# A change to a kernel

A Trainium2 kernel in Tile. Each change is traced through the code before it is run; then its result is given, and at the end why.

## The inputs

The reference program's inputs, by name, type and shape:

~~~text
x: float32 [2, 1024, 256]
ctx_1024: float32 [2, 77, 256]
fside_1x16xSxS2_0: float32 [1, 16, 1024, 77]
mask_Bx1x1xS2_ff0: float32 [2, 1, 1, 77]
L0_attn_Wq: float32 [256, 256]
L0_attn_Wk: float32 [256, 256]
L0_attn_Wv: float32 [256, 256]
L0_attn_Wff: float32 [256, 256]
L0_attn_bff: float32 [256]
L0_xattn_Wq: float32 [256, 1024]
L0_xattn_Wk: float32 [256, 1024]
L0_xattn_Wv: float32 [256, 1024]
L0_xattn_Wo: float32 [1024, 256]
L0_xattn_bo: float32 [256]
L0_ffn_ln_g: float32 [256]
L0_ffn_ln_b: float32 [256]
L0_ffn_attn_w: float32 [256, 256]
L0_ffn_attn_b: float32 [256]
L0_ffn_gate_w: float32 [256, 8]
L0_ffn_w1: float32 [8, 256, 1024]
L0_ffn_b1: float32 [8, 1024]
L0_ffn_w2: float32 [8, 1024, 256]
L0_ffn_b2: float32 [8, 256]
L0_ffn_next_w: float32 [256, 256]
L0_ffn_next_b: float32 [256]
L1_attn_adj_rows: int32 [32768]
L1_attn_adj_cols: int32 [32768]
L1_attn_adj_vals: float32 [32768]
L1_attn_wq: float32 [256, 64]
L1_attn_wk: float32 [256, 64]
L1_attn_wv_w: float32 [256, 256]
L1_attn_wv_b: float32 [256]
L1_attn_qkv_w: float32 [256, 1536]
L1_attn_out_w: float32 [512, 256]
L1_attn_out_b: float32 [256]
L1_attn_conv_w: float32 [8, 1, 33, 1]
L1_xattn_Wq: float32 [256, 1024]
L1_xattn_Wk: float32 [256, 1024]
L1_xattn_Wv: float32 [256, 1024]
L1_xattn_Wo: float32 [1024, 256]
L1_ffn_Wg: float32 [8, 256, 256]
L1_ffn_Wu: float32 [8, 256, 256]
L1_ffn_Wd: float32 [8, 256, 256]
L1_ffn_Wr: float32 [256, 8]
L1_ffn_temperature: float32 [1]
~~~

## The kernel

This version passes the check below. Parts that the changes do not touch are left out, as marked.

~~~python
import math
from contextlib import ExitStack
import concourse.bass as bass
import concourse.tile as tile
from concourse import bass_isa, mybir
from concourse._compat import with_exitstack
from concourse.masks import make_identity
F32 = mybir.dt.float32
F32R = mybir.dt.float32r
BF16 = mybir.dt.bfloat16
I32 = mybir.dt.int32
AF = mybir.ActivationFunctionType
ALU = mybir.AluOpType
AX = mybir.AxisListType
P = 128
B = 2
S = 1024
D = 256
NB = S // P
NT = B * NB
KV = 77
EPS = 1e-5
@with_exitstack
def decoder(ctx: ExitStack, tc: tile.TileContext, a: dict, out: bass.AP):
    nc = tc.nc
    V, SC, G, PE = nc.vector, nc.scalar, nc.gpsimd, nc.tensor
    const = ctx.enter_context(tc.tile_pool(name="const", bufs=1))
    small = ctx.enter_context(tc.tile_pool(name="small", bufs=2))
    xp = ctx.enter_context(tc.tile_pool(name="x", bufs=1))
    dram = ctx.enter_context(tc.tile_pool(name="scratch", bufs=1, space=bass.MemoryType.DRAM))
    pool = {}
    def open_pools(st, w=5, xt=4):
# ... lines 33 to 38 stand in the diff
        return pool["ps"].tile([P, 1024], F32, tag="big", name=name, bufs=3)
    def acc(name):
        return pool["ps"].tile([P, 512], F32, tag="acc", name=name, bufs=2)
# ... lines 42 to 47 stand in the diff
        t = pool["w"].tile([P, 2048], F32, tag="w", name=name)
        t = t[:, : c * n].rearrange("p (c n) -> p c n", c=c)
        nc.sync.dma_start(t, src.rearrange("(c p) n -> p c n", p=P))
        return t
    def load(name, src, pool=None, dtype=F32):
        t = (pool or const).tile(list(src.shape), dtype, tag=name, name=name, bufs=1)
        nc.sync.dma_start(t, src)
        return t
    def load_rows(name, src, pool=None):
        t = (pool or const).tile([P, src.shape[1]], F32, tag=name, name=name, bufs=1)
        nc.sync.dma_start(t, src.to_broadcast([P, src.shape[1]]))
        return t
    turn = [0]
    def evac(dst, src, scale=None, eng=None):
        if eng is None:
            turn[0] ^= 1
            eng = "s" if turn[0] else "v"
        if eng == "s":
            if scale is None:
                SC.copy(dst, src)
            else:
                SC.activation(dst, src, AF.Copy, scale=scale)
        elif scale is None:
            V.tensor_copy(dst, src)
        else:
            V.tensor_scalar_mul(dst, src, scale)
    def mm(o, lhsT, rhs, first=True, last=True):
        PE.matmul(o, lhsT=lhsT, rhs=rhs, start=first, stop=last)
    def mm3(o, l, r, first=True, last=True):
        mm(o, l[0], r[0], first, False)
        mm(o, l[0], r[1], False, False)
        mm(o, l[1], r[0], False, last)
    def cut(t, *idx):
        return t[0][idx], t[1][idx]
    def parts(pool, shape, tag, bufs=None):
        return tuple(
            pool.tile(shape, F32R, tag=tag + e, name=tag + e, bufs=bufs) for e in ("_hi", "_lo")
        )
    def bc(t, shape):
        return t.unsqueeze(2).to_broadcast(shape)
    ident = const.tile([P, P], F32, name="ident")
# ... lines 89 to 91 left out
    for t in range(NT):
        xt = xall[:, t, :]
        (nc.sync if t % 2 == 0 else nc.gpsimd).dma_start(xt, a["x"][t * P : (t + 1) * P, :])
        x.append(xt)
    def transposed(tiles, tag, pool, post=None):
        r = pool.tile([P, 2, S], F32, tag=tag, name=tag)
        for n in range(2):
            p = big("tr")
            p3 = p.rearrange("p (c n) -> p c n", c=2)
# ... lines 101 to 110 left out
    def transposed2(tiles, dst):
        for n in range(4):
            p = acc("tr")
            p3 = p.rearrange("p (c n) -> p c n", c=2)
# ... lines 115 to 122 left out
    def turn_tiles(tiles, dst):
        p = misc("tr")
        p3 = p.rearrange("p (c n) -> p c n", c=2)
        for i in range(2):
            for c in range(2):
                PE.transpose(p3[:, c, i * P : (i + 1) * P], tiles[i][:, c * P : (c + 1) * P], ident)
        split_psum(dst, p3)
    def split(dst, src):
        V.tensor_copy(dst[0], src)
        G.tensor_tensor(dst[1], src, dst[0], op=ALU.subtract)
    def split_psum(dst, src, scale=1.0):
        if scale == 1.0:
            SC.copy(dst[0], src)
            V.tensor_tensor(dst[1], src, dst[0], op=ALU.subtract)
        else:
            SC.activation(dst[0], src, AF.Copy, scale=scale)
            V.scalar_tensor_tensor(
                dst[1], src, scale, dst[0].bitcast(F32), op0=ALU.mult, op1=ALU.subtract
            )
    def x_transposed():
        return [transposed(x[b * NB : (b + 1) * NB], "xT", pool["xT"]) for b in range(B)]
# ... lines 144 to 148 left out
            st = small.tile([P, 6], F32, tag="st", name="st", bufs=4)
# ... lines 150 to 161 left out
    def add_rows(row):
        for t in range(NT):
            G.tensor_tensor(x[t], x[t], row, op=ALU.add)
# ... lines 165 to 176 left out
    def project_heads(name, w, cols, xT, pool, scale=None, bufs=2, add=None):
# ... lines 178 to 188 left out
        V.tensor_reduce(minus_max, s, axis=AX.X, op=ALU.max, negate=True)
# ... lines 190 to 201 left out
                pt = pool.tile([P, 2, 512], F32, tag="pt", name="pt", bufs=3)
                SC.activation(pt.rearrange("p i n -> p (i n)"), st, AF.Exp)
                flush()
                def values(o=o, pt=pt, s=s, ch=ch):
                    for i in range(2):
                        j = 2 * s + i
                        mm(o[: v(j).shape[1], :], v(j), pt[:, i, :], j == 0, j == NB - 1)
                    if s == NB // 2 - 1:
                        finish(o, ch)
# ... lines 211 to 213 left out
        after = None
# ... lines 215 to 234 left out
        for qt in range(NB):
            PE.transpose(p[:, qt * P : (qt + 1) * P], nm[:, qt, :], ident)
        return p
    def self_attention():
        HD = 16
        with ExitStack() as st:
# ... lines 241 to 252 left out
            zero = pp.tile([2, S], F32, name="zero", bufs=1)
# ... lines 254 to 330 left out
                nm = pp.tile([P, 32], F32, tag="nm", name="nm")
# ... lines 332 to 344 left out
            def values(b, g, i):
                q, k, v = qs[i], ks[i], vs[b]
                before = None
                acc_ = None
                def product(ch, kt, es):
# ... lines 350 to 354 left out
                    if kt == NB - 1:
# ... lines 356 to 360 left out
                        p4 = p.rearrange("p (t s e) -> p t s e", t=4, s=4)
# ... lines 362 to 371 left out
                for ch in range(2):
                    for kt in range(NB):
                        es = []
# ... lines 375 to 383 left out
                        before = (ch, kt, es)
                product(*before)
            def finish(b):
                oT = parts(pp, [P, 2, S], "xT", 1)
# ... lines 388 to 417 left out
            for i, (b, g) in enumerate(groups):
                if i == 0:
                    for _ in side:
                        pass
                    add_rows(bff)
                    stacks(1, *groups[1])
                nxt = maxima((i + 1) % 2) if i + 1 < len(groups) else iter(())
                for n, _ in enumerate(values(b, g, i % 2)):
# ... lines 426 to 428 left out
                        next(side, None)
                for _ in nxt:
                    pass
                if i + 2 < len(groups):
                    stacks(i % 2, *groups[i + 2])
                if i == 3:
# ... lines 435 to 504 stand in the diff
                V.tensor_tensor(
                    dst4, src, bias[:, hs, :].rearrange("p (k h) j -> p k h j", k=2), op=ALU.add
                )
# ... lines 508 to 594 stand in the diff
                cols = slice(u * 256, (u + 1) * 256)
                raw = pp.tile([P, 4, 2, 256], F32, tag="raw", name="raw", bufs=1)
                for k, n in enumerate(("Wq", "Wk", "Wv")):
                    nc.sync.dma_start(
                        raw[:, k, :, :], a["L0_xattn_" + n][:, cols].rearrange("(c p) n -> p c n", p=P)
                    )
                nc.sync.dma_start(raw[:, 3, :, :], a["L0_xattn_Wo"][cols, :].rearrange("(c p) n -> p c n", p=P))
                wt = parts(pp, [P, 3, 2, 256], "wt", 1)
                wo = parts(pp, [P, 2, 256], "wo", 2)
                for k in range(3):
                    split(cut(wt, slice(None), k), raw[:, k, :, :])
                split(wo, raw[:, 3, :, :])
                yield
                v = pp.tile([P, NB, 256], F32, tag="v", name="v")
                for j in range(4):
                    p = misc("v")
                    for i in range(2):
                        for c in range(2):
                            mm3(
# ... lines 614 to 659 left out
            scale = 0.125
            ready = {}
            def prepare():
                for b in range(B):
# ... lines 664 to 666 left out
                    for u in range(4):
# ... lines 668 to 670 left out
                        wt, wo, v = r
# ... lines 672 to 684 left out
            def scores(i):
                b, r, ch, qt, h = units[i]
                qa, ka, kl, wo, v = need((b, r))
                if (b, r, ch) not in chunks:
                    chunks[b, r, ch] = (
                        small.tile([P, 2, 2], F32, tag="z", name="z", bufs=4),
                        pp.tile([P, 2, NB, QW], F32, tag="pT", name="pT"),
                    )
                z, pT = chunks[b, r, ch]
                qs = slice(ch * QW + qt * P, ch * QW + (qt + 1) * P)
                mine = slice(h * 64, h * 64 + 64)
                s = pool["ps"].tile([P, S], F32, tag="s", name="s", bufs=2)
                for n in range(2):
                    ns = slice(n * 512, (n + 1) * 512)
                    mm(s[:, ns], qa[h][:, qs], ka[h][:, ns], True, False)
                for n in range(2):
                    ns = slice(n * 512, (n + 1) * 512)
                    mm(s[:, ns], qa[h][mine, qs], kl[mine, ns], False, True)
                nm = small.tile([P, 1], F32, tag="nm", name="nm", bufs=4)
                V.tensor_reduce(nm, s, axis=AX.X, op=ALU.max, negate=True)
                e = pp.tile([P, S], F32, tag="e", name="e", bufs=3)
                SC.activation(e, s, AF.Exp, bias=nm, accum_out=z[:, qt, h : h + 1])
                return e
# ... lines 708 to 711 left out
                    t = pool["ps"].tile([P, 4, P], F32, tag="t", name="t", bufs=2)
# ... lines 713 to 723 left out
                o = pool["ps"].tile([P, 512], F32, tag="o", name="o", bufs=1)
# ... lines 725 to 740 left out
                of = pp.tile([P, QW], F32, tag="of", name="of")
# ... lines 742 to 777 left out
    def positional_experts():
        E, FC = 8, 8
        with ExitStack() as st:
# ... lines 781 to 792 left out
            xT = x_transposed()
            xa = p3.tile([P, 2, B, S], F32, tag="xa", name="xa", bufs=1)
# ... lines 795 to 829 left out
            def hidden(e):
# ... lines 831 to 833 left out
                for g in range(2):
                    p = big("h")
                    p4 = p.rearrange("p (f b n) -> p f b n", f=4, b=B)
                    for i in range(4):
# ... lines 838 to 846 left out
                        SC.activation(
# ... lines 848 to 850 left out
                            bias=b1[:, e * FC + f : e * FC + f + 1],
                        )
                return e, h, w2
            def result(e, h, w2):
                y = p3.tile([P, 2, B, P], F32, tag="y", name="y")
                p = acc("y")
                p4 = p.rearrange("p (d b n) -> p d b n", d=2, b=B)
# ... lines 858 to 866 left out
                for dc in range(2):
                    V.tensor_scalar_add(
                        y[:, dc, :, :], p4[:, dc, :, :], b2[:, e * 2 + dc : e * 2 + dc + 1]
                    )
                for b in range(B):
                    t = b * NB + e
                    q = acc("nx")
                    for c in range(2):
                        mm(q[:, :D], y[:, c, b, :], nw[:, c, :], c == 0, c == 1)
                    g = p3.tile([P, D], F32, tag="g", name="g", bufs=3)
                    V.tensor_tensor(g, q[:, :D], nb, op=ALU.add)
                    SC.activation(g, g, AF.Gelu)
                    V.tensor_tensor(x[t], x[t], g, op=ALU.add)
            before = None
            for e in range(E):
                now = hidden(e)
                if before is not None:
                    result(*before)
# ... lines 885 to 923 stand in the diff
                band = load("band", a["L1_attn_band"], pn)
                xm = pn.tile([P, 2, B, LM], F32, name="xm", bufs=1)
                for b in range(B):
                    V.tensor_reduce(
                        xm[:, :, b, :],
                        xT[b].rearrange("p c (m l) -> p c m l", l=S // LM),
                        axis=AX.X,
                        op=ALU.add,
                    )
                qbd = []
                for b in range(B):
                    q = pn.tile([P, NP, P], F32, tag=f"qbd{b}", name=f"qbd{b}", bufs=1)
                    G.memset(q, 0.0)
                    qbd.append(q)
                kbd = pn.tile([P, NP, P], F32, name="kbd", bufs=1)
                G.memset(kbd, 0.0)
                kl = pn.tile([P, NP, B, LM], F32, name="kl", bufs=1)
                pq, pk = acc("ql"), acc("kl")
# ... lines 942 to 970 left out
                p3 = p.rearrange("p (g m) -> p g m", m=LM)
# ... lines 972 to 974 left out
                s8 = small.tile([P, 16], F32, tag="sm", name="s8")
# ... lines 976 to 1064 left out
                    t = small.tile([P, 16], F32, tag="sm", name="t1")
# ... lines 1066 to 1076 left out
                def landmarks_on_tokens(pr, k):
# ... lines 1078 to 1080 left out
                    nm = small.tile([P, 1], F32, tag="nm", name="nm3", bufs=4)
                    tot = small.tile([P, 4], F32, tag="tot", name="tot3", bufs=3)
# ... lines 1083 to 1101 left out
                for pr in range(NP):
                    cols = slice(pr * P, (pr + 1) * P)
# ... lines 1104 to 1114 left out
                for pr in range(NP):
# ... lines 1116 to 1120 left out
                    parts = []
# ... lines 1122 to 1143 left out
            pb = st.enter_context(tc.tile_pool(name="enc", bufs=2))
# ... lines 1145 to 1151 left out
            for i in range(NB):
                p = acc("xg")
                for pr in range(NP):
                    mm(p[:, :D], outT[:, pr, i * P : (i + 1) * P], wo[:, pr, :], pr == 0, pr == NP - 1)
                V.tensor_tensor(enc[:, 1, i, :], p[:, :D], ob, op=ALU.add)
                V.tensor_tensor(enc[:, 0, i, :], enc[:, 1, i, :], x[i], op=ALU.add)
                G.tensor_tensor(enc[:, 1, i, :], enc[:, 1, i, :], x[NB + i], op=ALU.add)
            encT = transposed([enc[:, 0, i, :] for i in range(NB)], "xT", pool["xT"])
            p = big("qk")
# ... lines 1161 to 1164 left out
                        wqk[:, c, :],
                        encT[:, c, n * 512 : (n + 1) * 512],
                        c == 0,
                        c == 1,
                    )
            qd = pb.tile([64, S], F32, name="qd", bufs=1)
# ... lines 1171 to 1184 stand in the diff
                    p = acc("val")
# ... lines 1186 to 1231 stand in the diff
            SC.activation(al, al, AF.Exp, bias=r2)
            V.tensor_reduce(r3, al, axis=AX.X, op=ALU.add)
            G.partition_all_reduce(r4, r3, P, bass_isa.ReduceOp.add)
            V.reciprocal(r4, r4)
            V.tensor_scalar_mul(al, al, r4)
            V.tensor_scalar_mul(nal, al, -1.0)
            for b in range(B):
                for i in range(NB):
                    t = b * NB + i
                    w = pb.tile([P, D], F32, tag="wei", name="wei")
                    y = pb.tile([P, D], F32, tag="y", name="y")
                    SC.activation(w, val[:, b, i, :], AF.Sigmoid, scale=nal[:, i : i + 1])
                    SC.activation(w, w, AF.Square)
                    V.scalar_tensor_tensor(
                        y, val[:, b, i, :], al[:, i : i + 1], enc[:, b, i, :], op0=ALU.mult, op1=ALU.subtract
                    )
                    V.tensor_tensor(y, y, w, op=ALU.mult)
# ... lines 1249 to 1291 stand in the diff
        E = 8
        C = 1.0 / math.e
        LO = 0.5 - math.log(4.0 / 3.0)
        HI = 0.5
        with ExitStack() as st:
            open_pools(st)
            p6 = st.enter_context(tc.tile_pool(name="re", bufs=2))
            wr = p6.tile([P, 2, E], F32, name="wr", bufs=1)
            nc.sync.dma_start(wr, a["L1_ffn_Wr"].rearrange("(c p) n -> p c n", p=P))
            tmp = load_rows("tmp", a["L1_ffn_temperature"], p6)
            xT = [parts(p6, [P, 2, S], f"xT{b}", bufs=1) for b in range(B)]
            for b in range(B):
                transposed2(x[b * NB : (b + 1) * NB], xT[b])
            wr2 = parts(p6, [P, 2, E], "wr2", bufs=1)
            V.tensor_copy(wr2[0], wr)
            V.tensor_tensor(wr2[1], wr, wr2[0], op=ALU.subtract)
            def e3(name):
                return p6.tile([P, NT, E], F32, name=name, tag=name, bufs=1)
            def e2(name):
# ... lines 1311 to 1338 left out
            G.iota(
                down_, pattern=[[-1, E]], base=E, channel_multiplier=0, allow_small_or_imprecise_dtypes=True
# ... lines 1341 to 1397 left out
            def back(e, wt, n, h2):
                for i in range(4):
                    t = n * 4 + i
                    p = bank("eo")
                    for ic in range(2):
                        mm3(
                            p[:, :D],
                            cut(h2, slice(None), ic, slice(i * P, (i + 1) * P)),
                            cut(wt, slice(None), 2, ic),
# ... lines 1407 to 1409 left out
                    V.scalar_tensor_tensor(
                        x[t], p[:, :D], w[:, t, e : e + 1], x[t], op0=ALU.mult, op1=ALU.add
# ... lines 1412 to 1414 left out
            before = None
            for e in range(E):
                wt = weights(e)
                for n in range(4):
                    now = front(e, wt, n)
                    if before is not None:
                        back(*before)
# ... lines 1422 to 1431 stand in the diff
def _layout(i):
    import numpy as np
    def by_partition(v):
        return v.reshape(-1, P).T
    conv = i["L1_attn_conv_w"].reshape(8, 33)
    band = np.zeros((P, 8, 160), conv.dtype)
    for p in range(P):
        band[p, :, p : p + 33] = conv[:, ::-1]
    r = {
        "x": i["x"].reshape(B * S, D),
# ... lines 1442 to 1447 stand in the diff
        "L0_attn_WffT": i["L0_attn_Wff"].T,
        "L0_attn_bff": i["L0_attn_bff"].reshape(1, D),
        "L0_xattn_bo": i["L0_xattn_bo"].reshape(1, D),
        "L0_xattn_bo2": by_partition(i["L0_xattn_bo"]),
        "L0_ffn_ln_g": by_partition(i["L0_ffn_ln_g"]),
        "L0_ffn_ln_b": by_partition(i["L0_ffn_ln_b"]),
# ... lines 1454 to 1456 left out
        "L0_ffn_next_b": i["L0_ffn_next_b"].reshape(1, D),
        "L1_attn_adj_rows": i["L1_attn_adj_rows"].reshape(P, 256),
        "L1_attn_adj_cols": i["L1_attn_adj_cols"].reshape(P, 256),
        "L1_attn_adj_vals": i["L1_attn_adj_vals"].reshape(P, 256),
        "L1_attn_wqk": np.concatenate([i["L1_attn_wq"], i["L1_attn_wk"]], axis=1),
        "L1_attn_wv_b": i["L1_attn_wv_b"].reshape(1, D),
        "L1_attn_out_b": i["L1_attn_out_b"].reshape(1, D),
        "L1_attn_band": band,
        "L1_ffn_temperature": i["L1_ffn_temperature"].reshape(1, 1),
# ... lines 1466 to 1472 stand in the diff
    return {k: np.ascontiguousarray(v) for k, v in r.items()}
def kernel(**inputs):
    import concourse.bacc as _bacc
    import numpy as _np
    from concourse.bass_utils import run_bass_kernel_spmd as _run
    arrays = _layout({k: _np.asarray(v) for k, v in inputs.items()})
    nc = _bacc.Bacc("TRN2", target_bir_lowering=False, num_devices=1)
# ... lines 1480 to 1483 left out
    out = nc.dram_tensor("out_x", (B * S, D), F32, kind="ExternalOutput").ap()
# ... lines 1485 to 1487 left out
    return r.results[0]["out_x"].reshape(B, S, D)
~~~

## The check

Each version is built for the chip and then run in the instruction-level simulator with its race detector on. The run must end, and the outputs must be finite and agree with the reference within bounds. A version can fail by a data race, a semaphore race, a deadlock, NaN or inf, wrong values, a read of memory that it has not written, or a refusal by the build. The simulator fills memory that was never written with NaN and refuses most reads of bytes that still belong to an earlier tile. Tile gives a tile its slot at its first write; tiles of one tag take their slots in the order in which the code first writes them, while other ready work may be reordered; a deadlock over slots is found when the kernel is built.

## Change 1, to the kernel above

~~~diff
--- before.py
+++ after.py
@@ -33,6 +33,7 @@
         pool["ps"] = st.enter_context(tc.tile_pool(name="ps", bufs=2, space=bass.MemoryType.PSUM))
         if w:
             pool["w"] = st.enter_context(tc.tile_pool(name="w", bufs=w))
+        pool["legacy"] = xt > 0
         if xt:
             pool["xT"] = st.enter_context(tc.tile_pool(name="xT", bufs=xt))
     def big(name):
@@ -42,6 +43,8 @@
     def bank(name):
         return pool["ps"].tile([P, 512], F32, tag="big", name=name, bufs=3)
     def misc(name):
+        if pool["legacy"]:
+            return acc(name)
         return pool["ps"].tile([P, 512], F32, tag="misc", name=name, bufs=1)
     def wtile(name, src):
         c, n = src.shape[0] // P, src.shape[1]
@@ -435,70 +438,107 @@
                     side = finish(0)
             for _ in finish(1):
                 pass
-    def context_kv(wk, wv, ctxT, pool):
-        kbd, v77 = [], []
-        for b in range(B):
-            k = pool.tile([P, 8, 2, KV], F32, tag=f"kbd{b}", name=f"kbd{b}", bufs=1)
-            G.memset(k, 0.0)
-            kbd.append(k)
+    C = 16 * KV
+    NC = -(-C // P)
+    def context_weights(pp, nm, scale):
+        gd = [[dram.tile([P, 2, C], F32, name=f"{nm}g{b}{i}") for i in range(2)] for b in range(B)]
+        ud = [[dram.tile([C, D], F32, name=f"{nm}u{b}{i}") for i in range(2)] for b in range(B)]
+        ctxT = pp.tile([P, 2, B * KV], F32, tag="ctxT", name="ctxT", bufs=1)
+        nc.sync.dma_start(ctxT, a["ctxT"].rearrange("(c p) n -> p c n", p=P))
         for pr in range(8):
-            p = acc("kc")
-            for c in range(2):
-                mm(p[:, : B * KV], wk[:, c, pr * P : (pr + 1) * P], ctxT[:, c, :], c == 0, c == 1)
-            for b in range(B):
-                for h in range(2):
-                    rows = slice(h * 64, h * 64 + 64)
-                    evac(kbd[b][rows, pr, h, :], p[rows, b * KV : (b + 1) * KV])
-        for b in range(B):
-            p = big("vc")
-            for n in range(2):
+            cols = slice(pr * P, (pr + 1) * P)
+            w = pp.tile([P, 4, 256], F32, tag="cw", name="cw")
+            nc.sync.dma_start(w[:, 0, :], a[nm + "_WqT"][cols, :])
+            for i, n in ((1, "_Wk"), (2, "_Wv")):
+                nc.sync.dma_start(
+                    w[:, i, :].rearrange("p (c n) -> p c n", c=2),
+                    a[nm + n][:, cols].rearrange("(c p) n -> p c n", p=P),
+                )
+            nc.sync.dma_start(w[:, 3, :], a[nm + "_Wo"][cols, :])
+            p = misc("ck")
+            for i in range(2):
                 for c in range(2):
                     mm(
-                        p[:KV, n * 512 : (n + 1) * 512],
-                        ctxT[:, c, b * KV : (b + 1) * KV],
-                        wv[:, c, n * 512 : (n + 1) * 512],
+                        p[:, i * 256 : i * 256 + B * KV],
+                        w[:, 1 + i, c * P : (c + 1) * P],
+                        ctxT[:, c, :],
                         c == 0,
                         c == 1,
                     )
-            vv = pool.tile([KV, 8, 2, P], F32, tag=f"v77{b}", name=f"v77{b}", bufs=1)
-            G.memset(vv, 0.0)
-            p4 = p[:KV, :].rearrange("p (r h e) -> p r h e", r=8, h=2)
+            kv = pp.tile([P, 2, B * KV], F32, tag="ckv", name="ckv")
+            SC.copy(kv, p.rearrange("p (i n) -> p i n", i=2)[:, :, : B * KV])
+            yield
+            g = pp.tile([P, 2, B, 2, KV], F32, tag="cg", name="cg", bufs=1)
             for h in range(2):
-                evac(vv[:, :, h, h * 64 : h * 64 + 64], p4[:, :, h, :])
-            v77.append(vv)
-        return kbd, v77
-    def context_q(wq, xTb, n, pool, scale=None):
-        q = pool.tile([P, 8, 512], F32, tag="qc", name="qc")
-        for g in range(4):
-            p = big("qc")
-            for i in range(2):
-                pr = g * 2 + i
+                r = slice(h * 64, h * 64 + 64)
+                p = misc("cg")
                 for c in range(2):
-                    mm(
-                        p[:, i * 512 : (i + 1) * 512],
-                        wq[:, c, pr * P : (pr + 1) * P],
-                        xTb[:, c, n * 512 : (n + 1) * 512],
-                        c == 0,
-                        c == 1,
-                    )
-            evac(q[:, g * 2 : g * 2 + 2, :].rearrange("p i n -> p (i n)"), p, scale)
-        return q
-    def context_scores(q, qt, kbd, pool, bias=None):
-        pr_ = pool.tile([P, 16, KV], F32, tag="pc", name="pc")
+                    mm(p[:, c * 256 : c * 256 + B * KV], w[r, 0, c * P : (c + 1) * P], kv[r, 0, :])
+                SC.activation(
+                    g[:, :, :, h, :],
+                    p.rearrange("p (c n) -> p c n", c=2)[:, :, : B * KV].rearrange("p c (b n) -> p c b n", b=B),
+                    AF.Copy,
+                    scale=scale,
+                )
+                yield
+            gh = parts(pp, [P, 2, B, 2, KV], "cgp", 1)
+            SC.copy(gh[0], g)
+            G.tensor_tensor(gh[1], g, gh[0], op=ALU.subtract)
+            for b in range(B):
+                for i in range(2):
+                    nc.sync.dma_start(
+                        gd[b][i][:, :, pr * 2 * KV : (pr + 1) * 2 * KV],
+                        gh[i].bitcast(F32)[:, :, b, :, :].rearrange("p c h n -> p c (h n)"),
+                    )
+            u = pp.tile([KV, B, 2, D], F32, tag="cu", name="cu", bufs=1)
+            for b in range(B):
+                p = misc("cu")
+                for h in range(2):
+                    r = slice(h * 64, h * 64 + 64)
+                    mm(p[:KV, h * D : (h + 1) * D], kv[r, 1, b * KV : (b + 1) * KV], w[r, 3, :])
+                SC.copy(u[:, b, :, :], p[:KV, :].rearrange("p (h n) -> p h n", h=2))
+                yield
+            uh = parts(pp, [KV, B, 2, D], "cup", 1)
+            SC.copy(uh[0], u)
+            G.tensor_tensor(uh[1], u, uh[0], op=ALU.subtract)
+            for b in range(B):
+                for i in range(2):
+                    nc.sync.dma_start(
+                        ud[b][i][pr * 2 * KV : (pr + 1) * 2 * KV, :].rearrange("(h j) n -> j h n", h=2),
+                        uh[i].bitcast(F32)[:, b, :, :],
+                    )
+            yield
+        yield gd, ud
+    def context_load(pp, saved, b):
+        g = parts(pp, [P, 2, C], f"g{b}", 1)
+        u = parts(pp, [P, NC, D], f"u{b}", 1)
+        for i in range(2):
+            nc.sync.dma_start(g[i].bitcast(F32), saved[0][b][i])
+            n = C // P
+            nc.sync.dma_start(
+                u[i].bitcast(F32)[:, :n, :], saved[1][b][i][: n * P, :].rearrange("(c p) n -> p c n", p=P)
+            )
+            nc.sync.dma_start(u[i].bitcast(F32)[: C - n * P, n, :], saved[1][b][i][n * P :, :])
+        return g, u
+    def context_scores(pp, xT, i, g, bias=None):
+        e = pp.tile([P, 16, KV], F32, tag="ce", name="ce", bufs=3)
         mx = small.tile([P, 16], F32, tag="mx", name="mx")
         for half in range(2):
-            s = big("sc")
-            s2 = s.rearrange("p (k n) -> p k n", k=2)
-            for i in range(4):
-                mm(
-                    s2[:, i // 2, (i % 2) * 2 * KV : (i % 2 + 1) * 2 * KV],
-                    q[:, half * 4 + i, qt * P : (qt + 1) * P],
-                    kbd[:, half * 4 + i, :, :].rearrange("p h j -> p (h j)"),
-                )
+            s = pool["ps"].tile([P, 2, 512], F32, tag="s", name="s", bufs=2)
+            for c in range(2):
+                for k in range(3):
+                    for q in range(2):
+                        o = (half * 2 + q) * 4 * KV
+                        mm(
+                            s[:, q, : 4 * KV],
+                            xT[k // 2][:, c, i * P : (i + 1) * P],
+                            g[k % 2][:, c, o : o + 4 * KV],
+                            c == 0 and k == 0,
+                            c == 1 and k == 2,
+                        )
             hs = slice(half * 8, half * 8 + 8)
-            dst = pr_[:, hs, :]
-            src = s2[:, :, : 4 * KV].rearrange("p k (h j) -> p k h j", h=4)
-            dst4 = dst.rearrange("p (k h) j -> p k h j", k=2)
+            src = s[:, :, : 4 * KV].rearrange("p k (h j) -> p k h j", h=4)
+            dst4 = e[:, hs, :].rearrange("p (k h) j -> p k h j", k=2)
             m = mx[:, hs]
             m4 = m.rearrange("p (k h) -> p k h", k=2).unsqueeze(3).to_broadcast([P, 2, 4, KV])
             if bias is not None:
@@ -508,87 +548,79 @@
                 src = dst4
             V.tensor_reduce(m, src, axis=AX.X, op=ALU.max)
             V.tensor_tensor(dst4, src, m4, op=ALU.subtract)
-        SC.activation(pr_, pr_, AF.Exp)
+        SC.activation(e, e, AF.Exp)
         sm = small.tile([P, 16], F32, tag="sm", name="sm")
-        V.tensor_reduce(sm, pr_, axis=AX.X, op=ALU.add)
+        V.tensor_reduce(sm, e, axis=AX.X, op=ALU.add)
         V.reciprocal(sm, sm)
-        G.tensor_tensor(pr_, pr_, bc(sm, [P, 16, KV]), op=ALU.mult)
-        return pr_
-    def context_values(pr_, v77, dst, pool):
-        for half in range(2):
-            t = big("pcT")
-            for i in range(8):
-                PE.transpose(t[:KV, i * P : (i + 1) * P], pr_[:, half * 8 + i, :], ident)
-            pt = pool.tile([KV, 8, P], F32, tag="pct", name="pct")
-            for h, eng in ((0, "v"), (1, "s")):
-                evac(
-                    pt[:, h * 4 : (h + 1) * 4, :].rearrange("p j n -> p (j n)"),
-                    t[:KV, h * 512 : (h + 1) * 512],
-                    eng=eng,
-                )
-            o = acc("oc")
-            for i in range(8):
-                pr, h = half * 4 + i // 2, i % 2
-                mm(o[:, (i // 2) * P : (i // 2 + 1) * P], v77[:, pr, h, :], pt[:, i, :], h == 0, h == 1)
-            evac(dst[:, half * 4 : half * 4 + 4, :], o.rearrange("p (i n) -> p i n", i=4), eng="s")
-    def cross_attention():
-        scale = 0.125
-        o1T = []
+        G.tensor_tensor(e, e, bc(sm, [P, 16, KV]), op=ALU.mult)
+        return e
+    def context_values(pp, e, u):
+        ef = e.rearrange("p h j -> p (h j)")
+        eT = parts(pp, [P, NC, P], "ceT")
+        for n in range(0, NC, 4):
+            t = pool["ps"].tile([P, 4, P], F32, tag="t", name="t", bufs=2)
+            m = min(4, NC - n)
+            full = sum((n + j + 1) * P <= C for j in range(m))
+            for j in range(m):
+                w = min(P, C - (n + j) * P)
+                PE.transpose(t[:w, j, :], ef[:, (n + j) * P : (n + j) * P + w], ident)
+            split_psum(cut(eT, slice(None), slice(n, n + full)), t[:, :full, :])
+            if full < m:
+                w = C % P
+                split_psum(cut(eT, slice(0, w), n + full), t[:w, full, :])
+        o = pool["ps"].tile([P, 512], F32, tag="o", name="o", bufs=1)
+        for c in range(NC):
+            w = min(P, C - c * P)
+            mm3(o[:, :D], cut(eT, slice(0, w), c), cut(u, slice(0, w), c), c == 0, c == NC - 1)
+        return o[:, :D]
+    def first_attention(saved):
+        out = []
         with ExitStack() as st:
-            open_pools(st)
-            xT = x_transposed()
-            wq = wtile("xwq", a["L0_xattn_Wq"])
-            wk = wtile("xwk", a["L0_xattn_Wk"])
-            wv = wtile("xwv", a["L0_xattn_Wv"])
-            wo = wtile("xwo", a["L0_xattn_Wo"])
-            pc = st.enter_context(tc.tile_pool(name="xa", bufs=2))
-            bo = load("bo", a["L0_xattn_bo2"], pc)
-            ctxT = pc.tile([P, 2, B * KV], F32, tag="ctxT", name="ctxT", bufs=1)
-            nc.sync.dma_start(ctxT, a["ctxT"].rearrange("(c p) n -> p c n", p=P))
-            kbd, v77 = context_kv(wk, wv, ctxT, pc)
+            open_pools(st, 0, 0)
+            pp = st.enter_context(tc.tile_pool(name="xa", bufs=2))
+            bor = load_rows("bor", a["L0_xattn_bo"], pp)
+            if saved is None:
+                for saved in context_weights(pp, "L0_xattn", 0.125):
+                    pass
             for b in range(B):
-                r = pool["xT"].tile([P, 2, S], F32, tag="xT", name="o1T")
-                o1T.append(r)
-                for n in range(2):
-                    q = context_q(wq, xT[b], n, pc, scale)
-                    oT = pc.tile([P, 8, 512], F32, tag="ocT", name="ocT", bufs=1)
-                    before = None
-                    for qt in range(5):
-                        pr_ = context_scores(q, qt, kbd[b], pc) if qt < 4 else None
-                        if before is not None:
-                            context_values(before, v77[b], oT[:, :, (qt - 1) * P : qt * P], pc)
-                        before = pr_
-                    for dc in range(2):
-                        p = acc("o1")
-                        for i in range(8):
-                            mm(p, wo[:, i, dc * P : (dc + 1) * P], oT[:, i, :], i == 0, i == 7)
-                        V.scalar_tensor_tensor(
-                            r[:, dc, n * 512 : (n + 1) * 512],
-                            p,
-                            bo[:, dc : dc + 1],
-                            xT[b][:, dc, n * 512 : (n + 1) * 512],
-                            op0=ALU.add,
-                            op1=ALU.add,
-                        )
-            saved = []
-            for b in range(B):
-                saved.append([])
-                for k, src in enumerate((o1T[b], xT[b])):
-                    t = parts(pc, [P, 2, S], "sp", 1)
-                    V.tensor_copy(t[0], src)
-                    V.tensor_tensor(t[1], src, t[0], op=ALU.subtract)
+                g, u = context_load(pp, saved, b)
+                xT = parts(pp, [P, 2, S], "xT", 1)
+                oT = parts(pp, [P, 2, S], "oT", 1)
+                for n in range(4):
+                    turn_tiles(
+                        x[b * NB + 2 * n : b * NB + 2 * n + 2],
+                        cut(xT, slice(None), slice(None), slice(n * 256, n * 256 + 256)),
+                    )
+                before = None
+                o1 = None
+                for i in range(NB + 1):
+                    now = context_scores(pp, xT, i, g) if i < NB else None
+                    if i < NB:
+                        G.tensor_tensor(x[b * NB + i], x[b * NB + i], bor, op=ALU.add)
+                    if before is not None:
+                        p = context_values(pp, before, u)
+                        j = i - 1
+                        if j % 2 == 0:
+                            o1 = pp.tile([P, 2, D], F32, tag="o1", name="o1")
+                        V.tensor_tensor(o1[:, j % 2, :], p, x[b * NB + j], op=ALU.add)
+                        if j % 2 == 1:
+                            turn_tiles(
+                                [o1[:, 0, :], o1[:, 1, :]],
+                                cut(oT, slice(None), slice(None), slice((j - 1) * P, (j + 1) * P)),
+                            )
+                    before = now
+                out.append([])
+                for k, t in enumerate((oT, xT)):
                     for i in range(2):
                         d = dram.tile([P, 2, S], F32, name=f"save{b}{k}{i}")
                         nc.sync.dma_start(d, t[i].bitcast(F32))
-                        saved[b].append(d)
-        return saved
+                        out[b].append(d)
+        return out
     def second_attention(saved):
         QW = 256
         with ExitStack() as st:
             open_pools(st, 0, 0)
             pp = st.enter_context(tc.tile_pool(name="xb", bufs=2))
-            bor = load_rows("bor", a["L0_xattn_bo"], pp)
-            add_rows(bor)
             o2 = parts(pp, [P, 2, S], "o2", 1)
             x2 = parts(pp, [P, 2, S], "x2", 1)
             def quarter(u, b):
@@ -885,39 +917,100 @@
                 before = now
             result(*before)
             norm(range(NT))
+    NE = 256
+    def edge_matrix(pp, matrix):
+        er = pp.tile([P, NE], I32, name="er", bufs=1)
+        ec = pp.tile([P, NE], I32, name="ec", bufs=1)
+        ev = pp.tile([P, NE], F32, name="ev", bufs=1)
+        for t, n in ((er, "rows"), (ec, "cols"), (ev, "vals")):
+            nc.sync.dma_start(t, a["L1_attn_adj_" + n])
+        zero = pp.tile([P, S], F32, name="ez", bufs=1)
+        V.memset(zero, 0.0)
+        for i in range(NB):
+            nc.sync.dma_start(matrix[i * P * S : (i + 1) * P * S, :].rearrange("(p n) o -> p (n o)", p=P), zero)
+        nc.sync.dma_start(matrix[S * S :, :], zero[:, 0:1])
+        yield
+        key = pp.tile([P, NE], F32, name="ekey", bufs=1)
+        t0 = pp.tile([P, NE], F32, name="et0", bufs=1)
+        t1 = pp.tile([P, NE], F32, name="et1", bufs=1)
+        spare = pp.tile([P, 1], F32, name="espare", bufs=1)
+        G.iota(spare, pattern=[[0, 1]], base=S * S, channel_multiplier=1, allow_small_or_imprecise_dtypes=True)
+        V.tensor_scalar(t0, ec, 0.0, float(S), op0=ALU.is_lt, op1=ALU.mult)
+        V.tensor_tensor(t0, t0, ec, op=ALU.add)
+        V.tensor_scalar(t0, t0, 0.0, S - 1.0, op0=ALU.max, op1=ALU.min)
+        V.tensor_scalar(t1, er, 0.0, S - 1.0, op0=ALU.max, op1=ALU.min)
+        V.scalar_tensor_tensor(key, t1, float(S), t0, op0=ALU.mult, op1=ALU.add)
+        V.tensor_tensor(t1, t1, er, op=ALU.is_equal)
+        V.tensor_scalar(key, key, spare, None, op0=ALU.subtract)
+        V.tensor_tensor(t1, key, t1, op=ALU.mult)
+        V.tensor_scalar(key, t1, spare, None, op0=ALU.add)
+        yield
+        rows = dram.tile([NE, P], F32, name="erows")
+        p = misc("ek")
+        for i in range(2):
+            PE.transpose(p[:, i * P : (i + 1) * P], key[:, i * P : (i + 1) * P], ident)
+        kT = pp.tile([P, 2, P], F32, name="ekT", bufs=1)
+        SC.copy(kT, p[:, : 2 * P].rearrange("p (i n) -> p i n", i=2))
+        nc.sync.dma_start(rows.rearrange("(i p) n -> p i n", p=P), kT)
+        v4 = pp.tile([P, NE, 4], BF16, name="ev4", bufs=1)
+        r = t0
+        V.tensor_copy(v4[:, :, 0], ev)
+        V.tensor_tensor(r, ev, v4[:, :, 0], op=ALU.subtract)
+        V.tensor_copy(v4[:, :, 1], r)
+        V.tensor_tensor(v4[:, :, 2], r, v4[:, :, 1], op=ALU.subtract)
+        e2 = pp.tile([P, 4], F32, name="e2", bufs=1)
+        i2 = pp.tile([P, 2], I32, name="ei2", bufs=1)
+        G.iota(i2[:, 0:1], pattern=[[0, 1]], base=(63 + 127) << 23, channel_multiplier=-(1 << 23))
+        G.iota(i2[:, 1:2], pattern=[[0, 1]], base=(127 - 63) << 23, channel_multiplier=1 << 23)
+        V.tensor_copy(e2[:, 0:2], i2.bitcast(F32))
+        V.tensor_copy(v4[:, :, 3], e2[:, 0:1].to_broadcast([P, NE]))
+        yield
+        BLK = 16
+        for k in range(NE // BLK):
+            cs = slice(k * BLK, (k + 1) * BLK)
+            kb = pp.tile([P, BLK, P], F32, tag="ekb", name="ekb", bufs=1)
+            nc.sync.dma_start(
+                kb.rearrange("p c n -> p (c n)"),
+                rows[cs, :].rearrange("(o c) n -> o (c n)", o=1).to_broadcast([P, BLK * P]),
+            )
+            same = pp.tile([P, BLK, P], BF16, tag="esame", name="esame", bufs=1)
+            V.tensor_tensor(same, kb, bc(key[:, cs], [P, BLK, P]), op=ALU.is_equal)
+            yield
+            p = misc("es")
+            for c in range(BLK):
+                mm(p[:, c * 4 : c * 4 + 4], same[:, c, :], v4[:, k * BLK + c, :])
+            p3 = p[:, : BLK * 4].rearrange("p (c f) -> p c f", f=4)
+            tot = pp.tile([P, BLK], F32, tag="etot", name="etot")
+            w = pp.tile([P, BLK], F32, tag="ew", name="ew")
+            idx = pp.tile([P, BLK], I32, tag="eidx", name="eidx")
+            V.tensor_reduce(tot, p3[:, :, 0:3], axis=AX.X, op=ALU.add)
+            V.tensor_scalar(w, p3[:, :, 3], e2[:, 1:2], 2.5, op0=ALU.mult, op1=ALU.is_le)
+            V.tensor_tensor(w, w, t1[:, cs], op=ALU.mult)
+            V.tensor_scalar(idx, w, spare, None, op0=ALU.add)
+            for c in range(BLK):
+                G.indirect_dma_start(
+                    out=matrix,
+                    out_offset=bass.IndirectOffsetOnAxis(ap=idx[:, c : c + 1], axis=0),
+                    in_=tot[:, c : c + 1],
+                    in_offset=None,
+                    compute_op=ALU.add,
+                )
+                yield
     def landmark_attention():
-        NP, LM, NE = 4, 64, 256
+        NP, LM = 4, 64
         with ExitStack() as st:
             open_pools(st)
             pe = st.enter_context(tc.tile_pool(name="edges", bufs=1))
-            dram = st.enter_context(tc.tile_pool(name="dram", bufs=1, space=bass.MemoryType.DRAM))
             xT = x_transposed()
             wq = wtile("nwq", a["L1_attn_qkv_w"][:, 0:512])
             wk = wtile("nwk", a["L1_attn_qkv_w"][:, 512:1024])
             wv = wtile("nwv", a["L1_attn_qkv_w"][:, 1024:1536])
             wo = wtile("nwo", a["L1_attn_out_w"])
-            er = load("er", a["L1_attn_adj_rows"], pe, I32)
-            ec = load("ec", a["L1_attn_adj_cols"], pe, I32)
-            ev = load("ev", a["L1_attn_adj_vals"], pe)
-            idx = pe.tile([P, NE], I32, name="idx")
-            lo = pe.tile([P, NE], F32, name="lo")
-            hi = pe.tile([P, NE], F32, name="hi")
-            t0 = pe.tile([P, NE], F32, name="t0")
-            t1 = pe.tile([P, NE], F32, name="t1")
-            ti = pe.tile([P, NE], I32, name="ti")
-            iota = pe.tile([P, P], F32, name="iota")
-            G.iota(
-                iota, pattern=[[1, P]], base=0, channel_multiplier=0, allow_small_or_imprecise_dtypes=True
-            )
-            V.tensor_scalar(t0, ec, 0.0, float(S), op0=ALU.is_lt, op1=ALU.mult)
-            V.tensor_tensor(t0, t0, ec, op=ALU.add)
-            V.tensor_scalar(t0, t0, 0.0, S - 1.0, op0=ALU.max, op1=ALU.min)
-            V.tensor_scalar(t1, er, 0.0, S - 1.0, op0=ALU.max, op1=ALU.min)
-            V.scalar_tensor_tensor(idx, t1, float(S), t0, op0=ALU.mult, op1=ALU.add)
-            V.tensor_single_scalar(ti, er, 7, op=ALU.arith_shift_right)
-            V.tensor_copy(hi, ti)
-            V.tensor_single_scalar(ti, er, P - 1, op=ALU.bitwise_and)
-            V.tensor_copy(lo, ti)
+            matrix = dram.tile([S * S + P, 1], F32, name="matrix")
+            with ExitStack() as se:
+                pee = se.enter_context(tc.tile_pool(name="em", bufs=2))
+                for _ in edge_matrix(pee, matrix):
+                    pass
             outT = pe.tile([P, NP, S], F32, name="outT")
             with ExitStack() as s2:
                 pn = s2.enter_context(tc.tile_pool(name="ny", bufs=2))
@@ -1171,14 +1264,18 @@
             kd = pb.tile([64, S], F32, name="kd", bufs=1)
             SC.copy(qd, p[0:64, :])
             V.tensor_copy(kd, p[64:128, :])
-            data = dram.tile([S, S], F32, name="data")
+            al = pb.tile([P, NB], F32, name="al", bufs=1)
             for i in range(NB):
+                em = pb.tile([P, S], F32, tag="em", name="em")
+                nc.sync.dma_start(
+                    em, matrix[i * P * S : (i + 1) * P * S, :].rearrange("(p n) o -> p (n o)", p=P)
+                )
                 p = big("data")
                 for n in range(2):
                     mm(p[:, n * 512 : (n + 1) * 512], qd[:, i * P : (i + 1) * P], kd[:, n * 512 : (n + 1) * 512])
-                d = pb.tile([P, S], F32, tag="d", name="d")
-                evac(d, p, 0.125)
-                nc.sync.dma_start(data[i * P : (i + 1) * P, :], d)
+                V.scalar_tensor_tensor(
+                    em, p, 0.125, em, op0=ALU.mult, op1=ALU.mult, accum_out=al[:, i : i + 1]
+                )
             val = pb.tile([P, B, NB, D], F32, name="val", bufs=1)
             for b in range(B):
                 for i in range(NB):
@@ -1186,46 +1283,11 @@
                     for c in range(2):
                         mm(p[:, :D], xT[b][:, c, i * P : (i + 1) * P], wvw[:, c, :], c == 0, c == 1)
                     V.tensor_tensor(val[:, b, i, :], p[:, :D], vb, op=ALU.add)
-            flat = data.rearrange("r (c o) -> (r c) o", o=1)
-            gat = pe.tile([P, NE], F32, name="gat")
-            ar = acc("ar")
-            BLK = 16
-            for blk in range(NE // BLK):
-                cs = slice(blk * BLK, (blk + 1) * BLK)
-                for c in range(blk * BLK, (blk + 1) * BLK):
-                    G.indirect_dma_start(
-                        out=gat[:, c : c + 1],
-                        out_offset=None,
-                        in_=flat,
-                        in_offset=bass.IndirectOffsetOnAxis(ap=idx[:, c : c + 1], axis=0),
-                    )
-                con = small.tile([P, BLK], F32, tag="con", name="con")
-                V.tensor_tensor(con, gat[:, cs], ev[:, cs], op=ALU.mult)
-                ohl = pb.tile([P, BLK, P], F32, tag="ohl", name="ohl")
-                V.tensor_tensor(
-                    ohl,
-                    iota.unsqueeze(1).to_broadcast([P, BLK, P]),
-                    bc(lo[:, cs], [P, BLK, P]),
-                    op=ALU.is_equal,
-                )
-                ohh = pb.tile([P, BLK, NB], F32, tag="ohh", name="ohh")
-                V.tensor_tensor(
-                    ohh,
-                    iota[:, :NB].unsqueeze(1).to_broadcast([P, BLK, NB]),
-                    bc(hi[:, cs], [P, BLK, NB]),
-                    op=ALU.is_equal,
-                )
-                V.tensor_tensor(ohh, ohh, bc(con, [P, BLK, NB]), op=ALU.mult)
-                for i in range(BLK):
-                    c = blk * BLK + i
-                    mm(ar[:, :NB], ohl[:, i, :], ohh[:, i, :], c == 0, c == NE - 1)
-            al = pb.tile([P, NB], F32, name="al", bufs=1)
             nal = pb.tile([P, NB], F32, name="nal", bufs=1)
             r1 = pb.tile([P, 1], F32, name="r1", bufs=1)
             r2 = pb.tile([P, 1], F32, name="r2", bufs=1)
             r3 = pb.tile([P, 1], F32, name="r3", bufs=1)
             r4 = pb.tile([P, 1], F32, name="r4", bufs=1)
-            V.tensor_copy(al, ar[:, :NB])
             V.tensor_reduce(r1, al, axis=AX.X, op=ALU.max)
             G.partition_all_reduce(r2, r1, P, bass_isa.ReduceOp.max)
             V.tensor_scalar_mul(r2, r2, -1.0)
@@ -1249,43 +1311,37 @@
                     G.tensor_tensor(y, y, enc[:, b, i, :], op=ALU.add)
                     V.scalar_tensor_tensor(x[t], y, 2.0, x[t], op0=ALU.mult, op1=ALU.add)
             norm(range(NT))
-    def biased_cross_attention():
+    def biased_cross_attention(saved):
         with ExitStack() as st:
-            open_pools(st)
-            wq = wtile("ywq", a["L1_xattn_Wq"])
-            wk = wtile("ywk", a["L1_xattn_Wk"])
-            wv = wtile("ywv", a["L1_xattn_Wv"])
-            wo = wtile("ywo", a["L1_xattn_Wo"])
-            pc = st.enter_context(tc.tile_pool(name="ya", bufs=2))
-            ctxT = pc.tile([P, 2, B * KV], F32, tag="ctxT", name="ctxT", bufs=1)
-            nc.sync.dma_start(ctxT, a["ctxT"].rearrange("(c p) n -> p c n", p=P))
-            mask = [load_rows(f"mask{b}", a["mask"][b : b + 1, :], pc) for b in range(B)]
-            xT = x_transposed()
-            kbd, v77 = context_kv(wk, wv, ctxT, pc)
-            def scores(n, qt, b, q, bias):
-                bm = pc.tile([P, 16, KV], F32, tag="bm", name="bm", bufs=1)
-                G.tensor_tensor(bm, bias, mask[b].unsqueeze(1).to_broadcast([P, 16, KV]), op=ALU.add)
-                return n * 4 + qt, b, context_scores(q[b], qt, kbd[b], pc, bm)
-            def values(i, b, pr_):
+            open_pools(st, 0, 0)
+            pp = st.enter_context(tc.tile_pool(name="ya", bufs=2))
+            if saved is None:
+                for saved in context_weights(pp, "L1_xattn", 1.0):
+                    pass
+            mask = [load_rows(f"mask{b}", a["mask"][b : b + 1, :], pp) for b in range(B)]
+            gu, xT = [], []
+            for b in range(B):
+                gu.append(context_load(pp, saved, b))
+                xT.append(parts(pp, [P, 2, S], f"xT{b}", 1))
+                for n in range(4):
+                    turn_tiles(
+                        x[b * NB + 2 * n : b * NB + 2 * n + 2],
+                        cut(xT[b], slice(None), slice(None), slice(n * 256, n * 256 + 256)),
+                    )
+            before = None
+            def values(i, b, e):
                 t = b * NB + i
-                oT = pc.tile([P, 8, P], F32, tag="ocT", name="ocT")
-                context_values(pr_, v77[b], oT, pc)
-                p = acc("yo")
-                for j in range(8):
-                    mm(p[:, :D], oT[:, j, :], wo[:, j, :], j == 0, j == 7)
-                V.tensor_tensor(x[t], x[t], p[:, :D], op=ALU.add)
-            before = None
-            for n in range(2):
-                q = [context_q(wq, xT[b], n, pc) for b in range(B)]
-                for qt in range(4):
-                    bias = pc.tile([P, 16, KV], F32, tag="bias", name="bias")
-                    i = n * 4 + qt
-                    nc.sync.dma_start(bias.rearrange("p h j -> p (h j)"), a["fside"][i * P : (i + 1) * P, :])
-                    for b in range(B):
-                        now = scores(n, qt, b, q, bias)
-                        if before is not None:
-                            values(*before)
-                        before = now
+                V.tensor_tensor(x[t], x[t], context_values(pp, e, gu[b][1]), op=ALU.add)
+            for i in range(NB):
+                bias = pp.tile([P, 16, KV], F32, tag="bias", name="bias", bufs=1)
+                nc.sync.dma_start(bias.rearrange("p h j -> p (h j)"), a["fside"][i * P : (i + 1) * P, :])
+                for b in range(B):
+                    bm = pp.tile([P, 16, KV], F32, tag="bm", name="bm", bufs=1)
+                    G.tensor_tensor(bm, bias, mask[b].unsqueeze(1).to_broadcast([P, 16, KV]), op=ALU.add)
+                    now = i, b, context_scores(pp, xT[b], i, gu[b][0], bm)
+                    if before is not None:
+                        values(*before)
+                    before = now
             values(*before)
             norm(range(NT))
     def routed_experts():
@@ -1422,10 +1478,10 @@
                     before = now
             back(*before)
     self_attention()
-    second_attention(cross_attention())
+    second_attention(first_attention(None))
     positional_experts()
     landmark_attention()
-    biased_cross_attention()
+    biased_cross_attention(None)
     routed_experts()
     for t in range(NT):
         nc.sync.dma_start(out[t * P : (t + 1) * P, :], x[t])
@@ -1442,6 +1498,8 @@
         "ctxT": i["ctx_1024"].transpose(2, 0, 1).reshape(D, B * KV),
         "fside": i["fside_1x16xSxS2_0"][0].transpose(1, 0, 2).reshape(S, 16 * KV),
         "mask": i["mask_Bx1x1xS2_ff0"].reshape(B, KV),
+        "L0_xattn_WqT": i["L0_xattn_Wq"].T,
+        "L1_xattn_WqT": i["L1_xattn_Wq"].T,
         "L0_attn_WqT": i["L0_attn_Wq"].T,
         "L0_attn_WkT": i["L0_attn_Wk"].T,
         "L0_attn_WvT": i["L0_attn_Wv"].T,
@@ -1466,7 +1524,7 @@
     }
     for k in (
         "L0_xattn_Wq L0_xattn_Wk L0_xattn_Wv L0_xattn_Wo L0_ffn_attn_w L0_ffn_w1 L0_ffn_w2 L0_ffn_next_w "
-        "L1_attn_wv_w L1_attn_qkv_w L1_attn_out_w L1_xattn_Wq L1_xattn_Wk L1_xattn_Wv L1_xattn_Wo "
+        "L1_attn_wv_w L1_attn_qkv_w L1_attn_out_w L1_xattn_Wk L1_xattn_Wv L1_xattn_Wo "
         "L1_ffn_Wg L1_ffn_Wu L1_ffn_Wd L1_ffn_Wr"
     ).split():
         r[k] = i[k]
~~~

### Trace

1. The hunks, in order.
- `open_pools` sets `pool["legacy"] = xt > 0`.
- `misc` returns an `acc` tile in legacy phases.
- `context_kv`, `context_q` are replaced by `context_weights`, `context_load` and a new `context_scores`. DRAM tiles `gd`, `ud`; SBUF tags `cw`, `ckv`, `cg`, `cgp`, `cu`, `cup`, `g{b}`, `u{b}`, `ce`; PSUM tags `misc`, `s`.
- New `context_values` (PSUM tags `t`, `o`) and `first_attention`; `add_rows(bor)` leaves `second_attention`.
- New `edge_matrix` scatter-adds into DRAM `matrix`.
- The edge loop of `landmark_attention` becomes a product with `em`, with `accum_out=al`.
- `biased_cross_attention` is rewritten; calls and layout follow.

2. PSUM banks in `first_attention`. `misc` 1 bank, `s` 2×2, `t` 2×1, `o` 1: 8 of 8, it fits. `biased_cross_attention` has the same four tags. In `landmark_attention` `misc` becomes `acc`, so no tag is added.

3. Shapes. C = 1232, NC = 10, C % P = 80. `gd` columns run pr·154 to (pr+1)·154; pr=7 ends at 1232. In `context_scores`, o = 0, 308, 616, 924, and the last ends at 1232. In `context_values`, n=0 and n=4 give full=4. n=8 gives m=2, full=1, and the tail has 80 partitions; `mm3` reads chunk 9 as `slice(0, 80)`, which is what `split_psum` and the last DMA of `context_load` write. The score groups for q=0 and q=1 interleave but lie in two banks, each opened by `c == 0 and k == 0`.

4. Matmuls `ck` and `cg`. `ck` uses 128 contraction partitions and closes group i=0 before i=1 opens in the same bank; the second start clears bits, not data. `cg` takes a fresh `misc("cg")` per h, and both matmuls into it use the same `r`. The single `misc` slot makes h=1 follow the ScalarE read of h=0, so these are ordered.

5. Matmuls `cu`. The lines are
`p = misc("cu")`, `for h in range(2): r = slice(h * 64, h * 64 + 64)`, `mm(p[:KV, h * D : (h + 1) * D], kv[r, 1, ...], w[r, 3, :])`.
Trip pr=0, b=0: h=0 reads operand partitions 0–63 and writes columns 0–255; h=1 reads partitions 64–127 and writes columns 256–511. `p` is [128, 512] fp32, one 2 KiB bank. Both write partitions 0–76, quadrants 0 to 2. The Trainium skill, "TensorE: Matmul & The Clock Gate", states that the row tile follows the start partition of the operands and that matmuls on distinct row groups run concurrently, starting a few nanoseconds apart. So these are two row tiles, rows 0 and 64.
Does anything separate them? They are neighbours on TensorE. `kv` and `w` are both complete before h=0, so h=1 has no new input to await. The columns are disjoint, so no data dependency exists, and the `SC.copy(u...)` comes after both. Tile gives two TensorE instructions queue order only. The Trainium skill, "PSUM — Partial Sum Buffer", states that different row tiles may not use one bank at once, that software must synchronise them, and that such a pair in one bank and quadrant raises the collision error at four or more fp32 columns; here there are 256. No line closes this. It is a PSUM bank conflict, repeated for 8 × 2 trips per call.

6. Does the kept `s` code in `scores` cover this? There the 128-row matmul and the `mine` matmul into one bank differ in tile size and are separated by a matmul into the other bank. In step 5 the two 64-row tiles are adjacent and disjoint, a different case, so the finding stands.

7. Values in the cross attention. `xT[k // 2]`, `g[k % 2]` give hi·hi, hi·lo, lo·hi. `turn_tiles` reads x before `G.tensor_tensor(x, x, bor)`, so `xT` holds x without the bias; o1 = p + x + bo equals the old `o1T`. x gets `bor` once per tile, as with the removed `add_rows`. The saved order is oT hi, lo, xT hi, lo, as before. The slots suffice: `ce` has 3 with two live, and `o` is read before its next write.

8. SBUF in `first_attention`, per partition, in bytes: ctxT 1232, cw 8192, ckv 2464, cg 2464, cgp 4928, cu 4096, cup 8192, g 39424, u 40960, xT 16384, oT 16384, ce 14784, ceT 20480, o1 4096, bor 1024, about 185,100, or 181 KiB; `xall` adds 16 KiB: 197 KiB. `biased_cross_attention`: the same weights 31,568, g and u 80,384, xT 32,768, ce 14,784, ceT 20,480, bias and bm 9,856, masks 616: 190,456; with `xall` 16,384 and `ident` 512 it is 207,352, against about 212,992 usable. The margin is about 5,500 bytes before padding and the `small` tiles, some of whose lines are left out. The printed tiles fit; a refusal for space cannot be shown.

9. Operands. GpSimd touches only SBUF in `gh`, `uh`, `e`, `bm`. `split_psum` has one PSUM input. The DMAs on `nc.sync` use `.bitcast(F32)` on both float32r sides, so none casts. `g[i]` and `u[i]` are written through an F32 view and read as float32r; the Trainium skill does not say how a build treats that, and the reload lines of `second_attention` are left out.

10. `edge_matrix`. Zero fill covers S·S rows plus 128 spare rows. Keys stay below 2^20+128, exact in fp32. `same[p, c, n]` compares key[n, c] with key[p, c], so the matmul sums duplicates within a column. Field 3 sums 2^(63−p) over matches; scaled by 2^(n−63), the own term is 1, an earlier neighbour adds at least 2, later ones add under 1. With `is_le 2.5` only the first duplicate keeps its index, and the others go to their own spare row, so indices are unique in one DMA. The iota values run from 190<<23 down to 63<<23 and from 64<<23 up to 191<<23, all inside int32. The 256 accumulating DMAs all name the whole `matrix` tile as output, which Tile tracks as write after write; the later `em` loads read the same tile. `al[p, i]` is the sum for row i·128+p, the layout of the old `ar`. Each column of `al` is written before the `tensor_reduce`.

11. Weighing. The space margin of step 8 and the float32r view of step 9 would be met at build, but neither is shown to fail. The pair of step 5 follows from printed lines and arises on the first trip of `context_weights` in `first_attention`, before any edge code runs. The version is forecast to fail by a PSUM bank conflict in the `cu` matmuls, with a build refusal as the second possibility.

Verdict before the run: it fails with a data race (chance of passing: 17 in 100).

### Result

The version failed with a data race.

~~~text
PsumBankConflict: PSUM bank conflict (core 0): PE WRITE(cu_5348) and the earlier PE WRITE(cu_5348) both use PSUM bank 0, partitions 0-31, and nothing orders them: the earlier instruction is PE instruction #1969 and engine PE is only synchronized with PE instructions through #1968. PSUM collision: two Tensor Engine matmuls from different row tiles (stationary operands at SBUF partitions 0 and 64, tiling mode 64x128) write the same PSUM bank quadrant (partitions 0-76 and 0-76) without ordering. The PE array runs different row tiles of one tiling mode concurrently; on trn2 this is NRT error 1004 (PSUM_COLLISION) at 4 or more fp32 columns per matmul and silently wrong sums at 1-2 columns.
Prior Instruction I-5349 :  PE Matmult wait:S[Activation_49]>=577 out=[dt.float32@cu_5348_set:[[512, 77], [1, 256]]] in=[dt.float32@cw_5318_set+768:[[1024, 64], [1, 256]], dt.float32@ckv_5328_set+154:[[308, 64], [1, 77]]] start_tensor_calc=True stop_tensor_calc=True tile_size=(64, 128) tile_position=(0, 0) 
Current Instruction I-5350 :  PE Matmult out=[dt.float32@cu_5348_set+256:[[512, 77], [1, 256]]] in=[dt.float32@cw_5318_set+66304:[[1024, 64], [1, 256]], dt.float32@ckv_5328_set+19866:[[308, 64], [1, 77]]] start_tensor_calc=True stop_tensor_calc=True tile_size=(64, 128) tile_position=(64, 0)  update:S[PE_49]+=2
~~~

## Trying a fix

Step 5 found it: the tile `cu_5348` takes both `h` matmuls. Prior I-5349 reads partitions from 0 and current I-5350 from 64, both in mode 64x128 into bank 0. A repair can put a wait between them; `cg`, with one `misc` tile per `h`, already has one.

~~~diff
--- before.py
+++ after.py
@@ -493,9 +493,9 @@
             u = pp.tile([KV, B, 2, D], F32, tag="cu", name="cu", bufs=1)
             for b in range(B):
-                p = misc("cu")
                 for h in range(2):
                     r = slice(h * 64, h * 64 + 64)
-                    mm(p[:KV, h * D : (h + 1) * D], kv[r, 1, b * KV : (b + 1) * KV], w[r, 3, :])
-                SC.copy(u[:, b, :, :], p[:KV, :].rearrange("p (h n) -> p h n", h=2))
+                    p = misc("cu")
+                    mm(p[:KV, :D], kv[r, 1, b * KV : (b + 1) * KV], w[r, 3, :])
+                    SC.copy(u[:, b, h, :], p[:KV, :D])
                 yield
             uh = parts(pp, [KV, B, 2, D], "cup", 1)
~~~

`misc` has one slot in these phases, so the h=1 matmul waits for the ScalarE read of h=0, which itself follows that matmul. The PSUM total stays at 8 banks, SBUF is unchanged, and each slot is released before the next write, so no deadlock over slots arises. The build has evidently accepted the space and the float32r views. The first fault stopped the run before the context scores, the edge scatter and the biased attention, so a second fault there is the main risk. Chance of passing: 77 in 100.

The patched version passed the check.

The run confirms that the `cu` conflict is gone and that nothing behind it fails in the simulator; the patched version was not run on a chip. The patch cures the fault: each `h` takes its own `misc` tile. It gives up any overlap of the two row tiles and uses two ScalarE copies per `b` where one stood. No other printed line shows the same slip.

## Why change 1 failed

The rule comes from the message and from the Trainium skill, "PSUM — Partial Sum Buffer": row tiles of one tiling mode must not write one bank and quadrant at once, and software has to order them. Before the change, `context_kv` read whole 128-partition operands and the products with `v77` read partitions 0–76, so all of them started at partition 0.

A chip would be harmed: at 256 fp32 columns the skill gives the collision error, status 1004 (not run on a chip).

The trace in hindsight. Step 5 decided it and holds. One side remark there is true as well, and I-5350 carries no wait in the message: "h=1 has no new input to await". `w[r, 3, :]` is a slice of `w[:, 3, :]`, loaded by one DMA, so that holds on recount. The patched version differs only in the `cu` loop, so it settles the space margin of step 8 (207,352 recounted) and the float32r view of step 9: the build accepts both. Its pass also covers `edge_matrix` of step 10, in the simulator only. Steps 8 and 9 rested in part on left-out lines; step 6's reading of the kept `s` matmuls is borne out by the pass, in the simulator only.

To carry over. When a change issues matmuls whose operands start at different partitions of one tiling mode (0 and 64 here), check which PSUM tile each writes: disjoint columns of one bank do not order them, so give row tiles that would write one bank and quadrant separate PSUM tiles, banks or quadrants, or put a wait or an explicit drain between the writes.
